# A change to a kernel

A Trainium2 kernel in raw Bass. Each change is traced through the code before it is run; then its result is given, and at the end why.

## The inputs

From the reference program:

~~~python
kernel_name = 'mk_gps_d1_gnn_r16_01db31'
~~~

The reference program's inputs, by name, type and shape:

~~~text
x: float32 [3125, 256]
src: int32 [53125]
dst: int32 [53125]
edge_weight: float32 [53125]
L0_gnn_W: float32 [256, 256]
L0_gnn_b: float32 [256]
L0_mix_Wq: float32 [256, 256]
L0_mix_Wk: float32 [256, 256]
L0_mix_Wv: float32 [256, 256]
L0_mix_Wm: float32 [256, 256]
L0_mix_W1: float32 [512, 512]
L0_mix_W2: float32 [512, 256]
L0_mix_g1: float32 [256]
L0_mix_b1: float32 [256]
L0_mix_g2: float32 [256]
L0_mix_b2: float32 [256]
L0_ffn_gate_w: float32 [256, 16]
L0_ffn_gate_b: float32 [16]
L0_ffn_w1: float32 [16, 256, 512]
L0_ffn_w2: float32 [16, 256, 512]
L0_ffn_w3: float32 [16, 512, 256]
~~~

## The kernel

This version passes the check below. Parts that the changes do not touch are left out, as marked.

~~~python
import math
from contextlib import ExitStack
import concourse.bass as bass
from concourse import mybir
ALU = mybir.AluOpType
ACT = mybir.ActivationFunctionType
F32 = mybir.dt.float32
BF16 = mybir.dt.bfloat16
I32 = mybir.dt.int32
AX = mybir.AxisListType.X
DVE = (mybir.EngineType.DVE,)
PE = (mybir.EngineType.PE,)
# ... lines 13 to 18 left out
def gps_layer(nc, x, src, dst, edge_weight, gnn_W, gnn_b, Wq, Wk, Wv, Wm, W1, W2, g1, b1, g2, b2,
# ... lines 20 to 26 left out
    NG = 13
    COLS = -(-E // P)
    GE = COLS // NG
    GT = GE
    LAST_ROW = E - (P - 1) * COLS
    BINS = NT
    CROSS = BINS - 1
    STEPS = GT + CROSS
    FIELDS = 7
    LOW = 64
    CH = 8
    CHUNKS = GE // CH
    GC = 4
    EVEN = P - 16
    ROUND = LAST // 16 * 16
# ... lines 42 to 48 stand in the diff
    UNITS = GT // 2 + PAIRS
    HID = W1.shape[1]
# ... lines 51 to 53 left out
    EHC = EH // P
# ... lines 55 to 58 left out
    assert NG == (NT + 1) // 2 and NT == U * TURNS and GE * NG == COLS and 0 < LAST_ROW <= COLS and ETILES % WS == 0
    assert N <= LOW * LOW
    assert NT % YS == 1 and NT // YS == 6 and 2 * KC * HID == 2 * YS * C and GE % CH == 0 and GT % GC == 0 and CROSS % 2 == 0 and CROSS <= 32 and GT % BATCH == 0 and CROSS % BATCH == 0
# ... lines 62 to 64 left out
    with ExitStack() as ctx:
        def sb(name, shape, dt=F32):
            return ctx.enter_context(nc.sbuf_tensor(name, shape, dt))
        def sem(name):
            return ctx.enter_context(nc.semaphore(name))
# ... lines 70 to 77 left out
        before = sb("before", [P, P])
        after = sb("after", [P, P])
# ... lines 80 to 114 left out
        assert CROSS == 3 * BATCH and 5 * COLS <= CROSS * P
# ... lines 116 to 119 left out
        pieces = sb("pieces", [P, COLS // 2, FIELDS, 2], BF16)
        piece = [pieces[:, :, f, :] for f in range(FIELDS)]
# ... lines 122 to 143 left out
        ends = sb("ends", [BINS, 1])
# ... lines 145 to 147 left out
        tile_no = sb("tile_no", [GT, 1])
        listT = sb("listT", [GT, P])
        met_first = sb("met_first", [GT, CROSS])
# ... lines 151 to 153 left out
        parts = sb("parts", [P, 3, GT])
# ... lines 155 to 204 left out
        psum = ctx.enter_context(nc.psum_tensor("psum", [P, 8 * 512], F32))
        bank = [psum[:, i * 512:(i + 1) * 512] for i in range(8)]
        cross_before, ends_col, ends_row, bins_of_tiles, in_order = (
            bank[7][:, 0:BINS], bank[7][0:BINS, 32:33], bank[7][0:GT, 40:40 + BINS], bank[7][:, 72:72 + GT],
            bank[7][:, 104:104 + FIELDS * GT])
        turned_list, picked_list = bank[7][0:GT, 352:352 + P], bank[7][:, 480:480 + CROSS]
        edges_padded, edges_loaded, weights_loaded, first_weights, zero_pad = sem("edges_padded"), sem("edges_loaded"), sem("weights_loaded"), sem("first_weights"), sem("zero_pad")
        gnn_loaded, late_weights = sem("gnn_loaded"), sem("late_weights")
        consts_ready, var_ready, std_ready, xn_ready, y_stored = sem("consts_ready"), sem("var_ready"), sem("std_ready"), sem("xn_ready"), [sem(f"y_stored{h}") for h in range(2)]
        x_loaded = [sem(f"x_loaded{i}") for i in range(TURNS)]
        gnn_turned, gnnT_ready = sem("gnn_turned"), sem("gnnT_ready")
        xn_turned, xnT_kept, y_made, y_kept, k_made, k_exp, k_ready = (
# ... lines 217 to 223 stand in the diff
        list_kept, list_turned, listT_kept, list_picked, picks_kept = (
            sem("list_kept"), sem("list_turned"), sem("listT_kept"), sem("list_picked"), sem("picks_kept"))
        gathered = [[sem(f"gathered{h}_{q}") for q in range(GT // GC)] for h in range(2)]
        slot_hot_ready = sem("slot_hot_ready")
        d_q, d_exp, d_elu, d_att, d_msg = sem("d_q"), sem("d_exp"), sem("d_elu"), sem("d_att"), sem("d_msg")
        d_msgT, d_msgT_kept, d_merged, d_n1 = sem("d_msgT"), sem("d_msgT_kept"), sem("d_merged"), sem("d_n1")
        d_n1T, d_n1T_kept, d_hidden, d_relu, d_down, d_down_read = (
            sem("d_n1T"), sem("d_n1T_kept"), sem("d_hidden"), sem("d_relu"), sem("d_down"), sem("d_down_read"))
        d_var, d_std = [sem(f"d_var{n}") for n in range(2)], [sem(f"d_std{n}") for n in range(2)]
        n3_ready, n3_stored, n3_turned, n3T_kept, gated, gate_made, gate_kept = sem("n3_ready"), sem("n3_stored"), sem("n3_turned"), sem("n3T_kept"), sem("gated"), sem("gate_made"), sem("gate_kept")
        logits_neg, exp_ready, choice_counts, choice_prefix, slots_ready = sem("logits_neg"), sem("exp_ready"), sem("choice_counts"), sem("choice_prefix"), sem("slots_ready")
        etiles_made, row_numbers, tile_numbers = sem("etiles_made"), sem("row_numbers"), sem("tile_numbers")
        places_made, tokens_summed, tokens_ready = sem("places_made"), sem("tokens_summed"), sem("tokens_ready")
        e_weights = [sem(f"e_weights{s}") for s in range(WS)]
        e_rows = [sem(f"e_rows{s}") for s in range(WS)]
        e_turned, e_feat, e_h1, e_h2, e_silu, e_hidden, e_out, e_out_sb = (
            sem("e_turned"), sem("e_feat"), sem("e_h1"), sem("e_h2"), sem("e_silu"), sem("e_hidden"), sem("e_out"), sem("e_out_sb"))
        e_saved = [sem(f"e_saved{s}") for s in range(WS)]
        chosen_back, out_ready, out_written = [sem(f"chosen_back{i}") for i in range(TURNS)], sem("out_ready"), sem("out_written")
        def pair_of(i):
            return list(range(2 * i, min(2 * i + 2, NT)))
# ... lines 245 to 258 left out
        def _(sp):
# ... lines 260 to 313 left out
            up, down = ((e_w1, ew1, KC), (e_w2, ew2, KC)), ((e_w3, ew3, EHC),)
# ... lines 315 to 352 left out
        def _(act):
            act.sem_inc(e_silu, 2)
            act.wait_ge(consts_ready, 1)
            def x_roots(i):
                own = slice(i % TURNS * U, (i % TURNS + 1) * U)
                act.wait_ge(var_ready, i + 1)
                act.activation(x_root[:, 0, own], x_stat[:, own, 7], ACT.Sqrt, bias=epsc[:, 0:1]).then_inc(std_ready, 1)
            def cross_hot(g, b):
                act.wait_ge(picks_kept, g + 1)
                if g >= 1:
                    act.wait_ge(met, (g - 1) * STEPS + GT + (b + 1) * BATCH)
                its = slice(b * BATCH, (b + 1) * BATCH)
                for j in range(BATCH):
                    act.activation(cross_hots[:, b * BATCH + j, :], iota[:, :], ACT.Abs, bias=picked[g % 2][:, b * BATCH + j:b * BATCH + j + 1])
                act.drain()
                act.activation(cross_hots[:, its, :], cross_hots[:, its, :], ACT.Relu, scale=-1.0, bias=1.0).then_inc(cross_hot_ready, 1)
            def first_scaled(i):
# ... lines 370 to 373 left out
                last.then_inc(d_n1, 1)
            def keep_list(g):
                act.wait_ge(list_turned, g + 1)
                act.activation(listT[:, :], turned_list, ACT.Copy).then_inc(listT_kept, 1)
# ... lines 378 to 395 left out
            def exp_keys(t):
# ... lines 397 to 401 left out
                act.activation(k_neg[:, t % KC, :], k_neg[:, t % KC, :], ACT.Exp, scale=-1.0).then_inc(k_exp, 1)
# ... lines 403 to 415 left out
            act.preload_act_table(ACT.Exp)
            for t in range(NT):
                exp_keys(t)
                if t == 13:
                    keep_list(0)
            def query_exp(i):
                act.wait_ge(d_q, i + 1)
                w = KC * len(pair_of(i)) * P
                act.activation(q_neg[:, 0:w], bank[5][:, 0:w], ACT.Relu, scale=-1.0)
                act.drain()
                act.activation(q_neg[:, 0:w], q_neg[:, 0:w], ACT.Exp, scale=-1.0).then_inc(d_exp, 1)
            def message_turned(i):
                act.wait_ge(d_msgT, i + 1)
                w = len(pair_of(i)) * P
                act.activation(feat[:, :, 0:w], bank[4][:, 0:KC * w].rearrange("p (k c) -> p k c", k=KC), ACT.Copy).then_inc(d_msgT_kept, 1)
            def std(n, i):
                act.wait_ge(d_var[n], i + 1)
                w = len(pair_of(i))
                act.activation(stat[:, n, 0:w, 8], stat[:, n, 0:w, 7], ACT.Sqrt, bias=epsc[:, 0:1]).then_inc(d_std[n], 1)
            def n1_turned(i):
                act.wait_ge(d_n1T, i + 1)
                w = len(pair_of(i)) * P
# ... lines 438 to 441 left out
            def hidden_relu(i, half):
                act.wait_ge(d_hidden, 2 * i + half + 1)
                w = len(pair_of(i)) * P
                act.activation(relu_h[:, 2 * half:2 * half + 2, 0:w], bank[5 + half][:, 0:2 * w].rearrange("p (m c) -> p m c", m=2),
                               ACT.Relu).then_inc(d_relu, 1)
            def scale_rows(g, q):
                h = g % 2
                act.wait_ge(gathered[h][q], 16 * GC * (g // 2 + 1))
                for t in range(q * GC, (q + 1) * GC):
                    last = act.activation(rows[h][:, t, :], rows[h][:, t, :], ACT.Copy, scale=weight[h][:, t:t + 1])
                last.then_inc(scaled, 1)
            scale_rows(0, 0)
            act.wait_ge(xk_added, NT)
            act.activation(XK[:, :, :], bank[5][:, :].rearrange("p (k c) -> p k c", k=KC), ACT.Copy).then_inc(xk_ready, 1)
            scale_rows(0, 1)
            query_exp(0)
            act.preload_act_table(ACT.Sqrt)
            act.wait_ge(weights_loaded, 16 * 8)
            for g in range(NG):
                more = g + 1 < NG
                if g == 0:
                    scale_rows(0, 2)
                    keep_list(1)
                    scale_rows(0, 3)
                    message_turned(0)
                    scale_rows(0, 4)
                    std(0, 0)
                    first_scaled(0)
                    scale_rows(0, 5)
# ... lines 471 to 505 stand in the diff
                    act.wait_ge(gate_made, t // 4 - 1)
                act.activation(n3T[:, t % 8, :], bank[t % 4][:, 0:C], ACT.Copy).then_inc(n3T_kept, 1)
# ... lines 508 to 524 left out
            act.preload_act_table(ACT.Exp)
            act.wait_ge(logits_neg, 1)
            act.activation(logits[:, :, :], logits[:, :, :], ACT.Exp).then_inc(exp_ready, 1)
# ... lines 528 to 530 left out
            act.preload_act_table(ACT.Silu)
# ... lines 532 to 539 left out
        def _(pool):
# ... lines 541 to 563 left out
            pool.iota(tile_no[:, :], [[0, 1]], base=0, channel_multiplier=1, allow_small_or_imprecise_dtypes=True)
# ... lines 565 to 586 left out
            def gather(g):
                h = g % 2
                pool.wait_ge(list_ready, g + 1)
# ... lines 590 to 593 left out
                for t in range(GT):
                    if g == 0:
                        pool.wait_ge(xk_added, min(9 + t // 2, NT))
                    if g >= 1 and (g - 1) * STEPS + STEPS * t // GT > 0:
                        pool.wait_ge(met, (g - 1) * STEPS + STEPS * t // GT)
# ... lines 599 to 602 left out
            for g in range(NG):
# ... lines 604 to 621 left out
        def _(pe):
            for s in (e_turned, e_h1, e_h2, e_out):
                pe.sem_inc(s, 2)
# ... lines 625 to 631 stand in the diff
                pe.matmul(ends_row, ones[:, 0:GT], count_end, start=True, stop=True)
                pe.matmul(ends_col, count_end, ones[:, 0:1], start=True, stop=True).then_inc(prefix_ready, 1)
            def reorder(g, k):
                pe.wait_ge(record_ready, g * CHUNKS + k + 1)
                pe.wait_ge(slot_hot_ready, g * CHUNKS + k + 1)
                if k == 0:
                    pe.matmul(bins_of_tiles, ones[0:BINS, :], meets[:, :], start=True, stop=True)
                for c in range(CH):
                    last = pe.matmul(in_order, in_slot[k % 2][:, c // 2, :, c % 2], record[k % 2][:, c // 2, :, :, c % 2].rearrange("p f t -> p (f t)"),
                                     start=(k == 0 and c == 0), stop=(k == CHUNKS - 1 and c == CH - 1))
# ... lines 642 to 647 stand in the diff
                pe.wait_ge(list_ready, g + 1)
                pe.matmul(picked_list, listT[:, :], met_first[:, :], start=True, stop=True)\
                    .then_inc(list_picked, 1)
# ... lines 651 to 689 left out
            prefix(0)
            pe.wait_ge(first_weights, 32)
            pe.wait_ge(y_kept, NT)
            for t in range(NT + 3):
# ... lines 694 to 697 left out
                if t in (4, 6, 8, 10):
                    reorder(0, (t - 4) // 2)
                if t == 13:
                    turn_list(0)
                if t == 15:
                    pick_list(0)
                if t == 17:
                    prefix(1)
                if t in (22, 23, 25, 27):
                    reorder(1, (22, 23, 25, 27).index(t))
# ... lines 708 to 716 left out
            def query(i):
                w = len(pair_of(i)) * P
                if i >= 1:
                    pe.wait_ge(d_relu, 2 * i - 1)
                for m in range(KC):
                    for k in range(KC):
                        last = pe.matmul(bank[5][:, m * w:(m + 1) * w], wq[:, k, m * P:(m + 1) * P], xnT[:, k, 2 * i * P:2 * i * P + w],
                                         start=(k == 0), stop=(k == KC - 1))
                last.then_inc(d_q, 1)
            def attend(i):
                w = len(pair_of(i)) * P
# ... lines 728 to 732 left out
                for j in range(len(pair_of(i))):
# ... lines 734 to 737 left out
            def turn_tok(i, produced, done):
                w = len(pair_of(i)) * P
                pe.wait_ge(produced, i + 1)
                if i >= 1:
                    pe.wait_ge(d_down_read, 2 * i)
                for j in range(len(pair_of(i))):
                    for k in range(KC):
                        last = pe.transpose(bank[4][:, k * w + j * P:k * w + (j + 1) * P], tok[:, j, k * P:(k + 1) * P], ident[:, :])
                last.then_inc(done, 1)
            def merge(i):
                pe.wait_ge(d_msgT_kept, i + 1)
                if i == 0:
                    pe.wait_ge(late_weights, 48)
                for j in range(len(pair_of(i))):
                    for k in range(KC):
                        last = pe.matmul(bank[5][:, j * C:(j + 1) * C], feat[:, k, j * P:(j + 1) * P], wm[:, k, :],
                                         start=(k == 0), stop=(k == KC - 1))
                last.then_inc(d_merged, 1)
            def hidden(i, m):
                w = len(pair_of(i)) * P
# ... lines 758 to 765 left out
            def down(i, j):
                if j == 0:
                    pe.wait_ge(d_relu, 2 * i + 2)
                for k in range(HC):
                    last = pe.matmul(bank[4][:, j * C:(j + 1) * C], relu_h[:, k, j * P:(j + 1) * P], w2[:, k, :],
# ... lines 771 to 816 stand in the diff
                _, row_of = nc.values_load_multi_w_load_instructions(
                    cross_row[h][0:1, :], engines=PE, min_val=0, max_val=GT - 1,
                    skip_runtime_bounds_check_because="tiles are clipped when the list is made")
                pe.sem_inc(rows_named, 1)
                for t in range(GT):
                    if t % GC == 0:
                        pe.wait_ge(scaled, (g * GT + t) // GC + 1)
                    if t % BATCH == 0:
                        pe.wait_ge(hot_ready, (g * GT + t) // BATCH + 1)
                    if t % 2 == 0 and g * UNITS + t // 2 >= RING:
# ... lines 827 to 833 stand in the diff
                        pe.wait_ge(cross_hot_ready, (g * CROSS + b) // BATCH + 1)
                    if b % 2 == 0:
                        pe.wait_ge(evicted, evictions_before(g, unit))
# ... lines 837 to 843 stand in the diff
                add_up(g)
            def turn_n3(t):
# ... lines 846 to 936 left out
        def _(dve):
# ... lines 938 to 961 left out
            def mark_bins(g):
                dve.tensor_tensor(in_bin[:, :, :], edges_of(bin_b, g).unsqueeze(1).to_broadcast([P, BINS, GE]),
# ... lines 964 to 1006 stand in the diff
                own = pieces[:, first:first + CH // 2, :, :].rearrange("p a f b -> p (a f) b")
                tiles = in_tile[:, :, :, :].rearrange("p a t b -> p a (t b)")
                dve.tensor_tensor(record[k % 2][:, :, :, :, :].rearrange("p a f t b -> p a f (t b)"),
                                  tiles.unsqueeze(2).to_broadcast([P, CH // 2, FIELDS, 2 * GT]),
                                  own.unsqueeze(2).to_broadcast([P, CH // 2 * FIELDS, GT, 2]), ALU.mult).then_inc(record_ready, 1)
            def mark_slots(g, k):
                if g * CHUNKS + k >= 2:
                    dve.wait_ge(reordered, g * CHUNKS + k - 1)
                whole = [P, CH // 2, P, 2]
                two = place_b[:, 1, k * CH:(k + 1) * CH].rearrange("p (a b) -> p a b", b=2)
# ... lines 1017 to 1032 stand in the diff
                dve.tensor_copy(bin_of[h][:, :], bins_of_tiles[0:1, :])
# ... lines 1034 to 1059 stand in the diff
                    skip_runtime_bounds_check_because="a tile's first edge lies in a bin")
                return its_bin
            def keep_picked(g):
                dve.wait_ge(list_picked, g + 1)
                dve.tensor_tensor(picked[g % 2][:, :], bin_base[:, :], picked_list, ALU.subtract).then_inc(picks_kept, 1)
# ... lines 1065 to 1118 left out
            keep_picked(0)
# ... lines 1120 to 1132 left out
            def hot_batch(g, t):
                first = (g * GT + t) % HOTS
                dve.tensor_tensor(hot[:, first:first + BATCH, :], iota[:, :].unsqueeze(1).to_broadcast([P, BATCH, P]),
                                  node_in_bin[g % 2][:, t:t + BATCH].unsqueeze(2).to_broadcast([P, BATCH, P]), ALU.is_equal).then_inc(hot_ready, 1)
            def evict_row(g, t, its_bin):
                own = agg[:, bass.ds(its_bin, 1), :].rearrange("p t c -> p (t c)")
                dve.wait_ge(met, g * STEPS + (t | 1) + 1)
                dve.wait_ge(evicted, g * EVICTS + t)
                dve.tensor_tensor(own, bank_of(g, t // 2)[:, (t % 2) * C:(t % 2 + 1) * C], own, ALU.add).then_inc(evicted, 1)
            def evict_pair(g, a):
                own = agg[:, 2 * a + 1:2 * a + 3, :].rearrange("p t c -> p (t c)")
                dve.wait_ge(met, g * STEPS + GT + 2 * a + 2)
                dve.wait_ge(evicted, g * EVICTS + GT + a)
                dve.tensor_tensor(own, bank_of(g, GT // 2 + a), own, ALU.add).then_inc(evicted, 1)
            def keys_and_values():
# ... lines 1148 to 1157 left out
            def query_elu(i):
                w = KC * len(pair_of(i)) * P
                dve.wait_ge(d_exp, i + 1)
                dve.scalar_tensor_tensor(q_elu[:, 0:w], bank[5][:, 0:w], 0.0, q_neg[:, 0:w], ALU.max, ALU.add).then_inc(d_elu, 1)
            def message_sums(i):
                n = len(pair_of(i))
                dve.wait_ge(d_att, i + 1)
# ... lines 1165 to 1175 stand in the diff
                for m in range(KC):
                    last = dve.scalar_tensor_tensor(
# ... lines 1178 to 1180 left out
                if j == len(pair_of(i)) - 1:
                    last.then_inc(d_msg, 1)
            def pair_stats(n, i, produced, b):
                dve.wait_ge(produced, i + 1)
# ... lines 1185 to 1191 stand in the diff
            def pair_root(n, i):
# ... lines 1193 to 1312 stand in the diff
            its_bin = first_bins
            for g in range(NG):
# ... lines 1315 to 1345 left out
            for c, chosen in ((0, hot1), (1, hot2)):
# ... lines 1347 to 1354 left out
                dve.tensor_tensor(chosen, iota_e, wide_of(pick), ALU.is_equal)
# ... lines 1356 to 1489 left out
            for i in range(TURNS):
                dve.wait_ge(chosen_back[i], 16 if i < TURNS - 1 else 48)
                for c in range(2):
                    for j in range(U):
                        t = i * U + j
                        done = dve.scalar_tensor_tensor(agg[:, t, :], backs[i][:, c, j, :], gates[:, c, t:t + 1], agg[:, t, :], ALU.mult, ALU.add)
# ... lines 1496 to 1519 left out
~~~

## The check

Each version is built for the chip and then run in the instruction-level simulator with its race detector on. The run must end, and the outputs must be finite and agree with the reference within bounds. A version can fail by a data race, a semaphore race, a deadlock, NaN or inf, wrong values, a read of memory that it has not written, or a refusal by the build. The simulator fills memory that was never written with NaN and refuses most reads of bytes that still belong to an earlier tile.

## Change 1, to the kernel above

~~~diff
--- before.py
+++ after.py
@@ -42,7 +42,6 @@
     YS = 4
     BATCH = 8
     HOTS = 2 * BATCH
-    LEAD = 6
     PAIRS = CROSS // 2
     EVICTS = GT + PAIRS
     RING = 4
@@ -217,7 +216,7 @@
             sem("xn_turned"), sem("xnT_kept"), sem("y_made"), sem("y_kept"), sem("k_made"), sem("k_exp"), sem("k_ready"))
         xk_added, keys_summed, xk_ready, kv_made, kvd_ready = sem("xk_added"), sem("keys_summed"), sem("xk_ready"), sem("kv_made"), sem("kvd_ready")
         base_ready, biases_loaded = sem("base_ready"), sem("biases_loaded")
-        counts_ready, prefix_ready, record_ready, reordered, list_ready = sem("counts_ready"), sem("prefix_ready"), sem("record_ready"), sem("reordered"), sem("list_ready")
+        counts_ready, prefix_ready, prefix_kept, record_ready, reordered, list_ready = sem("counts_ready"), sem("prefix_ready"), sem("prefix_kept"), sem("record_ready"), sem("reordered"), sem("list_ready")
         hot_ready, met, evicted, rows_named = sem("hot_ready"), sem("met"), sem("evicted"), sem("rows_named")
         scaled = sem("scaled")
         cross_hot_ready, d_root = sem("cross_hot_ready"), sem("d_root")
@@ -471,35 +470,45 @@
                     n1_turned(0)
                     scale_rows(0, 6)
                     scale_rows(0, 7)
-                if g >= 1:
-                    scale_rows(g, 6)
+                    cross_hot(0, 0)
+                    scale_rows(1, 0)
+                    cross_hot(0, 1)
+                    hidden_relu(0, 0)
+                    scale_rows(1, 1)
+                    scale_rows(1, 2)
+                    cross_hot(0, 2)
+                    hidden_relu(0, 1)
+                    act.preload_act_table(ACT.Exp)
+                    query_exp(1)
+                    act.preload_act_table(ACT.Sqrt)
+                    std(1, 0)
+                else:
+                    message_turned(g)
+                    if more:
+                        keep_list(g + 1)
                     scale_rows(g, 7)
+                    cross_hot(g, 0)
                     std(0, g)
-                if g >= 1 and more:
-                    keep_list(g + 1)
-                if g >= 1:
+                    if more:
+                        scale_rows(g + 1, 0)
                     first_scaled(g)
+                    if more:
+                        scale_rows(g + 1, 1)
                     n1_turned(g)
-                cross_hot(g, 0)
+                    cross_hot(g, 1)
+                    hidden_relu(g, 0)
+                    if more:
+                        act.preload_act_table(ACT.Exp)
+                        query_exp(g + 1)
+                        act.preload_act_table(ACT.Sqrt)
+                    hidden_relu(g, 1)
+                    cross_hot(g, 2)
+                    if more:
+                        scale_rows(g + 1, 2)
+                    std(1, g)
                 if more:
-                    scale_rows(g + 1, 0)
-                cross_hot(g, 1)
-                hidden_relu(g, 0)
-                if more:
-                    scale_rows(g + 1, 1)
-                    scale_rows(g + 1, 2)
-                cross_hot(g, 2)
-                hidden_relu(g, 1)
-                if more:
-                    act.preload_act_table(ACT.Exp)
-                    query_exp(g + 1)
-                    act.preload_act_table(ACT.Sqrt)
-                std(1, g)
-                if more:
-                    scale_rows(g + 1, 3)
-                    scale_rows(g + 1, 4)
-                    scale_rows(g + 1, 5)
-                    message_turned(g + 1)
+                    for q in (3, 4, 5, 6):
+                        scale_rows(g + 1, q)
             def turned(t):
                 act.wait_ge(n3_turned, t + 1)
                 if t >= 8 and t % 4 == 0:
@@ -625,7 +634,9 @@
             pe.wait_ge(consts_ready, 1)
             def prefix(g):
                 pe.wait_ge(counts_ready, g + 1)
-                if g >= 1:
+                if g >= 3:
+                    pe.wait_ge(list_kept, g)
+                elif g >= 1:
                     pe.wait_ge(picks_kept, g)
                 pe.matmul(cross_before, before[:, :], count_end, start=True, stop=False)
                 pe.matmul(cross_before, after[:, :], count_begin, start=False, stop=True)
@@ -642,6 +653,8 @@
                 last.then_inc(reordered, 1)
             def turn_list(g):
                 pe.wait_ge(list_kept, g + 1)
+                if 2 <= g < NG - 1:
+                    pe.wait_ge(prefix_kept, g + 2)
                 pe.transpose(turned_list, node[g % 2], ident[:, :]).then_inc(list_turned, 1)
             def pick_list(g):
                 pe.wait_ge(listT_kept, g + 1)
@@ -771,46 +784,71 @@
                                      start=(k == 0), stop=(k == HC - 1))
                 if j == len(pair_of(i)) - 1:
                     last.then_inc(d_down, 1)
+            def beside_first(step):
+                if step == 3:
+                    attend(0)
+                if step == 4:
+                    turn_list(1)
+                if step == 9:
+                    turn_tok(0, d_msg, d_msgT)
+                if step == 12:
+                    merge(0)
+                if step == 13:
+                    pick_list(1)
+                if step == 19:
+                    turn_tok(0, d_n1, d_n1T)
+                if step == 20:
+                    prefix(2)
+                if step == 21:
+                    hidden(0, 0)
+                if step == 22:
+                    hidden(0, 2)
+                if step == 23:
+                    hidden(0, 1)
+                if step == 25:
+                    query(1)
+                if step == 29:
+                    hidden(0, 3)
+                if step == 34:
+                    down(0, 0)
+                if step == 35:
+                    down(0, 1)
+                if step == 49:
+                    attend(1)
+                if step in (33, 40, 46, 54):
+                    reorder(2, (33, 40, 46, 54).index(step))
             def beside(g, step):
                 sorts, more = g + 2 < NG, g + 1 < NG
-                if g == 0 and step == 3:
-                    attend(0)
-                if step == (9 if g == 0 else 1):
+                if step == 0 and sorts:
+                    prefix(g + 2)
+                if step == 3:
                     turn_tok(g, d_msg, d_msgT)
                 if step == 4 and more:
                     turn_list(g + 1)
-                if step == (12 if g == 0 else 5):
+                if step == 7:
                     merge(g)
-                if step == 13 and more:
+                if step == 9 and more:
                     pick_list(g + 1)
-                if step == (19 if g == 0 else 15):
+                if step == 19:
                     turn_tok(g, d_n1, d_n1T)
-                if step == (21 if g == 0 else 19):
+                if step == 22:
                     hidden(g, 0)
-                if step == 20 and sorts:
-                    prefix(g + 2)
-                if step == (23 if g == 0 else 21):
+                if step == 23:
                     hidden(g, 1)
-                if step == 22:
+                if step == 25:
                     hidden(g, 2)
-                if step == 25 and more:
+                if step == 26 and more:
                     query(g + 1)
-                if step == 29:
+                if step == 28:
                     hidden(g, 3)
-                if step == 33 and sorts:
-                    reorder(g + 2, 0)
+                if step in (20, 24, 29, 32) and sorts:
+                    reorder(g + 2, (20, 24, 29, 32).index(step))
                 if step == 34:
                     down(g, 0)
                 if step == 35 and len(pair_of(g)) == 2:
                     down(g, 1)
-                if step == 40 and sorts:
-                    reorder(g + 2, 1)
-                if step == 46 and sorts:
-                    reorder(g + 2, 2)
-                if step == 49 and more:
+                if step == 40 and more:
                     attend(g + 1)
-                if step == 54 and sorts:
-                    reorder(g + 2, 3)
             def add_up(g):
                 h = g % 2
                 pe.wait_ge(list_ready, g + 1)
@@ -827,7 +865,10 @@
                         pe.wait_ge(evicted, evictions_before(g, t // 2))
                     pe.matmul(bank_of(g, t // 2)[:, (t % 2) * C:(t % 2 + 1) * C], hot[:, (g * GT + t) % HOTS, :], rows[h][:, t, :],
                               start=True, stop=True).then_inc(met, 1)
-                    beside(g, t)
+                    if g == 0:
+                        beside_first(t)
+                    else:
+                        beside(g, t)
                 for b in range(CROSS):
                     unit = GT // 2 + b // 2
                     if b % BATCH == 0:
@@ -837,7 +878,10 @@
                     pe.matmul(bank_of(g, unit)[:, (b % 2) * C:(b % 2 + 1) * C], cross_hots[:, b, :],
                               rows[h][:, bass.ds(row_of[b], 1), :].rearrange("p t c -> p (t c)"),
                               start=True, stop=True).then_inc(met, 1)
-                    beside(g, GT + b)
+                    if g == 0:
+                        beside_first(GT + b)
+                    else:
+                        beside(g, GT + b)
             pe.wait_ge(weights_loaded, 16 * 8)
             query(0)
             for g in range(NG):
@@ -964,43 +1008,45 @@
                                   bin_no[:, :, :], ALU.is_equal)
             def count_marks(g):
                 flat = in_bin[:, :, :].rearrange("p b c -> p (b c)")
-                dve.drain()
                 dve.tensor_tensor_scan(count[:, 1:1 + BINS * GE], flat, flat, 0.0, ALU.add, ALU.max).then_inc(counts_ready, 1)
             places = count[:, 1:1 + BINS * GE].rearrange("p (b c) -> p b c", c=GE)
             def add_prefix(g):
                 dve.wait_ge(prefix_ready, g + 1)
                 dve.scalar_tensor_tensor(places, cross_before.unsqueeze(2).to_broadcast([P, BINS, GE]), -1.0, places,
                                          ALU.add, ALU.add)
-                dve.tensor_copy(ends[:, :], ends_col)
+                dve.tensor_copy(ends[:, :], ends_col).then_inc(prefix_kept, 1)
             def mask_places(g):
-                dve.drain()
                 dve.tensor_tensor(places, places, in_bin[:, :, :], ALU.mult)
                 dve.tensor_scalar(meets[:, :], tile_start[:, :], ends[:, 0:1], None, ALU.is_ge)
             def sum_places(g):
-                dve.drain()
                 with nc.allow_low_precision(reason="each sum is one whole number and zeros"):
                     dve.tensor_reduce(place_i[:, 0, :], places.rearrange("p b c -> p c b"), AX, ALU.add)
             def split_places(g):
-                dve.drain()
                 dve.tensor_scalar(place_i[:, 1, :], place_i[:, 0, :], 7, None, ALU.arith_shift_right)
                 dve.tensor_scalar(place_i[:, 2, :], place_i[:, 0, :], P - 1, None, ALU.bitwise_and)
-                dve.drain()
+            def keep_places(g):
                 dve.tensor_copy(place_b[:, :, :], place_i[:, 1:3, :])
             def count_bins(g):
                 mark_bins(g)
+                dve.drain()
                 count_marks(g)
             def find_places(g):
-                for part in (add_prefix, mask_places, sum_places, split_places):
-                    part(g)
+                add_prefix(g)
+                dve.drain()
+                mask_places(g)
+                dve.drain()
+                sum_places(g)
+                dve.drain()
+                split_places(g)
+                dve.drain()
+                keep_places(g)
             def mark_tiles(g, k):
                 own = slice(k * CH, (k + 1) * CH)
-                dve.drain()
                 whole = [P, CH // 2, GT, 2]
                 two = place_b[:, 0, own].rearrange("p (a b) -> p a b", b=2)
                 dve.tensor_tensor(in_tile[:, :, :, :], two.unsqueeze(2).to_broadcast(whole), tile_of[:, :, :].unsqueeze(1).to_broadcast(whole),
                                   ALU.is_equal)
             def make_record(g, k):
-                dve.drain()
                 if g * CHUNKS + k >= 2:
                     dve.wait_ge(reordered, g * CHUNKS + k - 1)
                 first = (g * GE + k * CH) // 2
@@ -1017,16 +1063,18 @@
                 dve.tensor_tensor(in_slot[k % 2][:, :, :, :], two.unsqueeze(2).to_broadcast(whole), slot_no[:, :, :].unsqueeze(1).to_broadcast(whole),
                                   ALU.is_equal).then_inc(slot_hot_ready, 1)
             def make_records(g, k):
+                dve.drain()
                 mark_tiles(g, k)
                 mark_slots(g, k)
+                dve.drain()
                 make_record(g, k)
+            in_fields = in_order.rearrange("p (f t) -> p f t", f=FIELDS)
+            def read_parts(g):
+                dve.wait_ge(reordered, (g + 1) * CHUNKS)
+                dve.tensor_copy(parts[:, :, :], in_fields[:, 1:FIELDS:2, :])
             def read_list(g):
                 h = g % 2
-                dve.wait_ge(reordered, (g + 1) * CHUNKS)
-                dve.drain()
-                part = in_order.rearrange("p (f t) -> p f t", f=FIELDS)
-                dve.tensor_copy(parts[:, :, :], part[:, 1:FIELDS:2, :])
-                dve.drain()
+                part = in_fields
                 dve.tensor_tensor(node[h], part[:, 0, :], parts[:, 0, :], ALU.add)
                 dve.tensor_tensor(gather_i[h][:, :], part[:, 2, :], parts[:, 1, :], ALU.add)
                 dve.tensor_tensor(weight[h], part[:, 4, :], parts[:, 2, :], ALU.add)
@@ -1034,26 +1082,33 @@
                 dve.tensor_copy(start_i[:, 0, :], ends_row[:, 0:CROSS])
             def place_list(g):
                 h = g % 2
-                dve.drain()
                 dve.tensor_tensor(weight[h], in_order[:, 6 * GT:7 * GT], weight[h], ALU.add)
                 dve.scalar_tensor_tensor(node_in_bin[h][:, :], bins_of_tiles, -float(P), node[h], ALU.mult, ALU.add)\
                     .then_inc(list_kept, 1)
                 dve.tensor_scalar(start_i[:, 1, :], start_i[:, 0, :], 7, None, ALU.arith_shift_right)
                 dve.tensor_scalar(start_i[:, 2, :], start_i[:, 0, :], P - 1, None, ALU.bitwise_and)
             def clip_starts(g):
-                dve.drain()
                 dve.tensor_scalar(start_i[:, 2, :], start_i[:, 2, :], 0.0, float(GT), ALU.is_equal, ALU.mult)
                 dve.tensor_scalar(cross_row[g % 2][:, :], start_i[0:1, 1, :], float(GT - 1), None, ALU.min)
             def drop_whole(g):
-                dve.drain()
                 dve.tensor_tensor(start_i[:, 3, :], start_i[:, 1, :], start_i[:, 2, :], ALU.max)
             def mark_starts(g):
-                dve.drain()
-                dve.tensor_scalar(met_first[:, :], start_i[:, 3, :], tile_no[:, 0:1], None, ALU.is_equal)
-                dve.drain().then_inc(list_ready, 1)
+                dve.tensor_scalar(met_first[:, :], start_i[:, 3, :], tile_no[:, 0:1], None, ALU.is_equal).then_inc(list_ready, 1)
+            def end_list(g):
+                dve.drain()
+                clip_starts(g)
+                dve.drain()
+                drop_whole(g)
+                dve.drain()
+                mark_starts(g)
             def make_list(g):
-                for part in (read_list, place_list, clip_starts, drop_whole, mark_starts):
-                    part(g)
+                dve.drain()
+                read_parts(g)
+                dve.drain()
+                read_list(g)
+                dve.drain()
+                place_list(g)
+                end_list(g)
             def bins_named(g):
                 _, its_bin = nc.values_load_multi_w_load_instructions(
                     bin_of[g % 2][0:1, :], engines=DVE, min_val=0, max_val=BINS - 1,
@@ -1165,11 +1220,10 @@
                 for j in range(n):
                     both = bank[5 + j][:, 0:KC * (P + HPC)].rearrange("p (m c) -> p m c", m=KC)
                     dve.tensor_scalar(tiny[:, j, 0:KC * HPC].rearrange("p (m a) -> p m a", m=KC), both[:, :, P:P + HPC], ATT_EPS, None, ALU.add)
-                dve.drain()
+            def message_shares(i):
+                n = len(pair_of(i))
                 dve.reciprocal(tiny[:, 2:2 + n, 0:KC * HPC], tiny[:, 0:n, 0:KC * HPC])
             def message(i, j):
-                if j == 0:
-                    dve.drain()
                 if j >= len(pair_of(i)):
                     return
                 both = bank[5 + j][:, 0:KC * (P + HPC)].rearrange("p (m c) -> p m c", m=KC)
@@ -1185,7 +1239,6 @@
                 for j in range(len(pair_of(i))):
                     dve.bn_stats(stat[:, n, j, 0:6], bank[b][:, j * C:(j + 1) * C])
             def pair_moments(n, i):
-                dve.drain()
                 for j in range(len(pair_of(i))):
                     last = dve.bn_aggr(stat[:, n, j, 6:8], stat[:, n, j, 0:6])
                 last.then_inc(d_var[n], 1)
@@ -1193,120 +1246,188 @@
                 w = len(pair_of(i))
                 dve.wait_ge(d_std[n], i + 1)
                 dve.reciprocal(stat[:, n, 0:w, 9], stat[:, n, 0:w, 8])
-                dve.drain()
             def first_root(i):
                 pair_root(0, i)
+                dve.drain()
                 w = len(pair_of(i))
                 dve.scalar_tensor_tensor(stat[:, 0, 0:w, 10], stat[:, 0, 0:w, 6], -1.0, stat[:, 0, 0:w, 9], ALU.mult, ALU.mult).then_inc(d_root, 1)
             def centre(i, j):
-                if j == 0:
-                    pair_root(1, i)
                 if j < len(pair_of(i)):
                     dve.scalar_tensor_tensor(tok[:, j, :], bank[4][:, j * C:(j + 1) * C], stat[:, 1, j, 6:7], g2r[:, :],
                                              ALU.subtract, ALU.mult).then_inc(d_down_read, 1)
             def add_dense(i, j):
                 if j < len(pair_of(i)):
                     t = 2 * i + j
-                    dve.drain()
                     dve.scalar_tensor_tensor(agg[:, t, :], tok[:, j, :], stat[:, 1, j, 9:10], agg[:, t, :], ALU.mult, ALU.add)
+            def beside_first(step):
+                if step == 1:
+                    keys_and_values()
+                    query_elu(0)
+                if step == 4:
+                    message_sums(0)
+                    dve.drain()
+                    message_shares(0)
+                    dve.drain()
+                if step in (5, 6):
+                    message(0, step - 5)
+                if step == 11:
+                    mark_bins(2)
+                    keep_picked(1)
+                if step == 13:
+                    dve.drain()
+                    count_marks(2)
+                    pair_stats(0, 0, d_merged, 5)
+                if step == 14:
+                    dve.drain()
+                    pair_moments(0, 0)
+                if step == 16:
+                    first_root(0)
+                if step == 17:
+                    add_prefix(2)
+                if step == 18:
+                    dve.drain()
+                    mask_places(2)
+                if step == 19:
+                    dve.drain()
+                    sum_places(2)
+                if step == 20:
+                    dve.drain()
+                    split_places(2)
+                    dve.drain()
+                    keep_places(2)
+                if step in (21, 27, 31, 37):
+                    dve.drain()
+                    mark_tiles(2, (21, 27, 31, 37).index(step))
+                if step in (24, 30, 36, 43):
+                    dve.drain()
+                    make_record(2, (24, 30, 36, 43).index(step))
+                if step in (26, 29, 38, 44):
+                    mark_slots(2, (26, 29, 38, 44).index(step))
+                if step == 36:
+                    pair_stats(1, 0, d_down, 4)
+                if step == 37:
+                    dve.drain()
+                    pair_moments(1, 0)
+                if step == 39:
+                    query_elu(1)
+                if step == 40:
+                    mark_bins(3)
+                if step == 42:
+                    pair_root(1, 0)
+                    centre(0, 0)
+                if step == 43:
+                    centre(0, 1)
+                if step == 45:
+                    dve.drain()
+                    add_dense(0, 0)
+                    add_dense(0, 1)
+                    dve.drain()
+                if step == 47:
+                    count_marks(3)
+                if step == 50:
+                    hot_batch(1, 0)
+                    message_sums(1)
+                    dve.drain()
+                    message_shares(1)
+                if step == 51:
+                    dve.drain()
+                    message(1, 0)
+                if step == 53:
+                    message(1, 1)
+                if step == 54:
+                    read_parts(2)
+                    dve.drain()
+                    read_list(2)
+                if step == 55:
+                    dve.drain()
+                    place_list(2)
+                    end_list(2)
                     dve.drain()
             def beside(g, step):
-                sorts, more = g + 2 < NG, g + 1 < NG
-                if g == 0:
-                    if step == 1:
-                        keys_and_values()
-                        query_elu(0)
-                    if step == 4:
-                        message_sums(0)
-                    if step in (5, 6):
-                        message(0, step - 5)
-                if g >= 1 and step == 0 and more:
-                    clip_starts(g + 1)
-                if g >= 1 and step == 2 and more:
-                    drop_whole(g + 1)
-                if g >= 1 and step == 3 and more:
-                    mark_starts(g + 1)
-                if step == (13 if g == 0 else 4):
+                sorts, more, counts = g + 2 < NG, g + 1 < NG, g + 3 < NG
+                if step == 0 and sorts:
+                    add_prefix(g + 2)
+                if step == 2 and sorts:
+                    mask_places(g + 2)
+                if step == 4 and sorts:
+                    sum_places(g + 2)
+                if step == 6 and sorts:
+                    split_places(g + 2)
+                if step == 8 and sorts:
+                    keep_places(g + 2)
+                if step == 9:
                     pair_stats(0, g, d_merged, 5)
-                if step == (14 if g == 0 else 5):
+                if step in (10, 14, 19, 23) and sorts:
+                    mark_tiles(g + 2, (10, 14, 19, 23).index(step))
+                if step == 11:
                     pair_moments(0, g)
-                if step == (16 if g == 0 else 7):
-                    first_root(g)
-                if step == 11 and sorts:
-                    mark_bins(g + 2)
                 if step == 11 and more:
                     keep_picked(g + 1)
-                if step == 13 and sorts:
-                    count_marks(g + 2)
-                if step == 17 and sorts:
-                    add_prefix(g + 2)
-                if step == 18 and sorts:
-                    mask_places(g + 2)
-                if step == 19 and sorts:
-                    sum_places(g + 2)
-                if step == 20 and sorts:
-                    split_places(g + 2)
-                if step == 21 and sorts:
-                    mark_tiles(g + 2, 0)
-                if step == 24 and sorts:
-                    make_record(g + 2, 0)
-                if step == 26 and sorts:
-                    mark_slots(g + 2, 0)
-                if step == 27 and sorts:
-                    mark_tiles(g + 2, 1)
-                if step == 29 and sorts:
-                    mark_slots(g + 2, 1)
-                if step == 30 and sorts:
-                    make_record(g + 2, 1)
-                if step == 31 and sorts:
-                    mark_tiles(g + 2, 2)
-                if step == 36 and sorts:
-                    make_record(g + 2, 2)
-                if step == 36:
+                if step in (12, 16, 21, 25) and sorts:
+                    make_record(g + 2, (12, 16, 21, 25).index(step))
+                if step in (13, 18, 22, 26) and sorts:
+                    mark_slots(g + 2, (13, 18, 22, 26).index(step))
+                if step == 15:
+                    first_root(g)
+                if step == 28 and more:
+                    hot_batch(g + 1, 0)
+                if step == 30 and counts:
+                    mark_bins(g + 3)
+                if step == 33 and counts:
+                    count_marks(g + 3)
+                if step == 35 and more:
+                    query_elu(g + 1)
+                if step == 35 and sorts:
+                    read_parts(g + 2)
+                if step == 37:
                     pair_stats(1, g, d_down, 4)
-                if step == 37 and sorts:
-                    mark_tiles(g + 2, 3)
-                if step == 38 and sorts:
-                    mark_slots(g + 2, 2)
-                if step == 37:
+                if step == 39 and sorts:
+                    read_list(g + 2)
+                if step == 41:
                     pair_moments(1, g)
-                if step == 39 and more:
-                    query_elu(g + 1)
-                if step == 42:
+                if step == 43 and sorts:
+                    place_list(g + 2)
+                if step == 43 and more:
+                    message_sums(g + 1)
+                if step == 45:
                     centre(g, 0)
-                if step == 43 and sorts:
-                    make_record(g + 2, 3)
-                if step == 44 and sorts:
-                    mark_slots(g + 2, 3)
-                if step == 43:
+                    pair_root(1, g)
+                if step == 47 and sorts:
+                    clip_starts(g + 2)
+                if step == 47 and more:
+                    message_shares(g + 1)
+                if step == 47:
                     centre(g, 1)
-                if step == 45:
-                    add_dense(g, 0)
-                if step == 48:
-                    add_dense(g, 1)
-                if step == 50 and more:
-                    message_sums(g + 1)
-                if step == 51 and more:
+                if step in (49, 51):
+                    meets_pair = 2 * g + (step - 49) // 2 in range(step - 32, step - 28)
+                    if meets_pair:
+                        dve.drain()
+                    add_dense(g, (step - 49) // 2)
+                    if meets_pair:
+                        dve.drain()
+                if step == 51 and sorts:
+                    drop_whole(g + 2)
+                if step == 53 and more:
                     message(g + 1, 0)
-                if step == 53 and more:
+                if step == 55 and more:
                     message(g + 1, 1)
-                if step == 54 and sorts:
-                    read_list(g + 2)
                 if step == 55 and sorts:
-                    place_list(g + 2)
+                    mark_starts(g + 2)
             def add_up(g, its_bin):
                 if g == 0:
                     hot_batch(0, 0)
                 for step in range(STEPS):
-                    ahead = g * STEPS + step + LEAD
-                    if ahead % BATCH == 0 and ahead < NG * STEPS and ahead % STEPS < GT:
-                        hot_batch(ahead // STEPS, ahead % STEPS)
+                    if step in (2, 8, 18):
+                        hot_batch(g, 8 * (2, 8, 18).index(step) + 8)
                     if step < GT:
                         evict_row(g, step, its_bin[step])
                     elif step % 2 == 1:
                         evict_pair(g, (step - GT) // 2)
-                    beside(g, step)
-                    if g + 1 < NG and step == 34:
+                    if g == 0:
+                        beside_first(step)
+                    else:
+                        beside(g, step)
+                    if g + 1 < NG and step == GT + 1:
                         its_bin = bins_named(g + 1)
                 return its_bin
             dve.wait_ge(base_ready, 1)
~~~

### Trace

1. Hunks, in order.
- `LEAD` goes; semaphore `prefix_kept` is added.
- ACT: group 0 keeps its own order; groups g>=1 get a new one (`message_turned`, `keep_list`, `scale_rows(g, 7)`, `cross_hot`, `std` and so on).
- PE: `prefix(g)` for g>=3 waits on `list_kept` instead of `picks_kept`; `turn_list` for 2<=g<12 waits on `prefix_kept`; `beside_first` is split from `beside`, with new steps.
- DVE: drains leave the helpers `count_marks`, `mask_places`, `sum_places`, `split_places`, `mark_tiles`, `make_record`, `read_list`, `place_list`, `clip_starts`, `drop_whole`, `mark_starts`, `message_sums`, `message`, `pair_moments`, `pair_root`, `add_dense` and move to callers; `list_ready` sits on `mark_starts`.
- DVE `beside(g)` is rescheduled and almost free of drains; hot batches come at steps 2, 8, 18 and 28; `bins_named` comes at step 33.

2. Constants. BATCH=8 and `CROSS == 3 * BATCH` give CROSS=24, NT=25, NG=13. The step lists and hot batches 8, 16, 24 fit GT=32, so STEPS=56, PAIRS=12, EVICTS=44, CHUNKS=4.

3. What replaces the drains? `evict_row` has `dve.wait_ge(evicted, g * EVICTS + t)`, so the evict at step t starts after that of t-1 finished. Work in beside(t-2) was issued before evict(t-1). The Trainium skill calls the VectorE queue strict FIFO, and says a semaphore removes the same-engine read-after-write hazard. Up to step 31, producer to consumer therefore needs two steps. Past 32, evicts occur on odd steps only: evict_pair at s+4 waits for that of s+2, which follows beside(s). The distance needed there is four.

4. Row-phase chains for g>=1. `add_prefix` 0, `mask_places` 2, `sum_places` 4, `split_places` 6, `keep_places` 8, `mark_tiles` 10: each gap is two. Tiles 10/14/19/23 feed records 12/16/21/25, two each. `pair_stats` 9 to `pair_moments` 11 is two. `first_root` at 15 has its own drain after `pair_root`. `mark_bins` 30 to `count_marks` 33: evict_pair at 33 waits for g*44+32, row 31, which follows beside(30). All close.

5. Cross-phase chains. `read_parts` 35, `read_list` 39, `place_list` 43, `clip_starts` 47, `drop_whole` 51, `mark_starts` 55: four each. `pair_stats` 37, `pair_moments` 41, `centre` 45. `pair_root` at 45 feeds `add_dense` at 49; `centre` 47 feeds `add_dense` 51. `message_sums` 43, `message_shares` 47, `message` 53 and 55. All are at least four.

6. Can `add_dense` collide on `agg` with an eviction? At 49, evict_pair(a=8) is in flight on bins 17, 18 and the next, at 51, takes 19, 20. `range(step - 32, step - 28)` is 17..20, with a drain on both sides. At 51 the bins are 19..22 and the range is 19..22. The pair at 47 was waited for by the one at 49, and the one at 53 waits for 51, issued after the add at 49. Exact.

7. Hot slots, HOTS=16. Batch 16 at step 8 overwrites tiles 0..7; `evict_row(7)` has waited for `met` g*56+8. Batch 24 at step 18 overwrites 8..15, after met 18. Batch (g+1, 0) at step 28 overwrites 16..23, after met 30. For its hot slots, PE at tile 8, 16, 24 needs DVE only at steps 2, 8, 18. Group 0 issues its (1, 0) at step 50. No overwrite and no cycle here.

8. Bank 7, group g>=1. `prefix(g+2)` at PE step 0 waits for `list_kept` g+2, made by `place_list(g+1)` at step 43 of the previous group, whose last bank 7 read carries that increment. For g=1 it is 3, from `place_list(2)` at step 55 of `beside_first`. `counts_ready` g+3 comes from step 33 of group g-1 (47 in group 0). `keep_picked(g)` also came earlier on DVE.
`add_prefix(g+2)` then reads bank 7. The next PE write is `turn_list(g+1)`, which waits for `prefix_kept` (g+1)+2 = g+3, exactly the count after `add_prefix(g+2)`. List 12 has no prefix 13 and is excluded by `g < NG - 1`.
ACT `keep_list(g+1)` precedes `pick_list` through `listT_kept`; DVE `keep_picked(g+1)` at 11 precedes `mark_slots` at 13, which `reorder(g+2, 0)` awaits.

9. Does another start flag cut the accumulation in `in_order`? A first matmul clears written bits of the whole bank on the 32-partition quadrants it writes, per the Trainium skill. Reorders are at 20, 24, 29, 32; prefix is at 0, turn_list at 4, pick_list at 9. Nothing falls between. In group 0 the reorders at 33..54 follow the prefix at 20. Closed.

10. Reorder waits. Chunk 0 at PE 20 needs DVE 12 and 13; record k=2 at DVE 21 needs `reordered` (g+2)*4+1, from PE 20. Chunk 1 at 24 needs 16 and 18; record k=3 at 25 needs PE 24. Chunks 2 and 3 at 29 and 32 need 22 and 26. `read_parts` at 35 needs PE 32. No cycle.

11. ACT against PE and DVE, g=1. `message_turned` needs `turn_tok` at PE 3, which needs `d_msg` from DVE 55 and `d_down_read` from 45/47 of the previous group (43 and earlier in group 0). `keep_list` needs PE 4. Tiles 0..27 were scaled before this: `scale_rows(g, 6)` needs pool at met (g-1)*56+47, and PE step 46 there needs nothing later from ACT. `std(0)` needs DVE 11, and `keep_picked` there needs PE 9, which needs `keep_list`, already issued.
`first_scaled` needs DVE 15; PE 19 needs `first_scaled`; PE 22 needs `n1_turned`. `query` at 26 needs `d_relu` 2g+1 from `hidden_relu(g, 0)`, before `query_exp` in ACT order. PE 34 needs `hidden_relu(g, 1)`; step 48 needs `cross_hot(g, 2)`, which waits only for `picks_kept` and group g-1's met. DVE 35 needs `query_exp`, PE 40 needs `d_elu`, DVE 43 needs PE 40. `pair_root` at 45 needs `std(1, g)`, which needs moments at 41. Group 12 skips the `more` parts. No cycle.

12. Are list buffers overwritten too early? `read_list(g+2)` at 39 writes `weight[g % 2]`, `gather_i` and `bin_of`. `scale_rows(g, 7)` and the gathers precede PE tile 28, and DVE has met 38. `node_in_bin` is rewritten at 43, after the last hot batch of g at 18. `cross_row[g % 2]` at 47 follows cross matmuls that already used `row_of`. `met_first` at 55 follows `pick_list(g+1)`. `tok` is rewritten by `message` at 53/55, after `add_dense` at 49/51.

13. Group 0 and startup. `beside_first` restores the drains: 4, 13, 14, 18 to 21, the tile and record steps, 45, 50, 51, 54, 55. `mark_bins(3)` at 40 is drained at 43 and 45 before `count_marks(3)` at 47. `make_list` drains before each part. Startup calls and any further use of `LEAD` lie in lines left out; the verdict does not rest on them.

14. Weighing. No failing interleaving was found. The riskiest new access is the drain-free reads in `beside`, closed by `dve.wait_ge(evicted, ...)` with gaps of two and four; next is bank 7 at step 0, closed by `list_kept` and `prefix_kept`. The forecast is a pass, with the residual risk in the density of hazards and the unseen lines.

Verdict before the run: it passes the check (chance of passing: 80 in 100).

### Result

The version passed the check. It also gave the right result on a Trainium2 chip.

## Why change 1 passed

A near version failed with a data race:

~~~text
PsumBankConflict: PSUM bank conflict (core 0): DVE READ(psum) and the earlier PE WRITE(psum) both use PSUM bank 7, partitions 0-31, and nothing orders them: the earlier instruction is PE instruction #447 and engine DVE is only synchronized with PE instructions through #439.
Prior Instruction I-5202 :  PE Matmult wait:S[list_kept]>=3 out=[dt.float32@psum_set+3936:[[4096, 32], [1, 128]]] in=[dt.float32@ident_set:[[128, 128], [1, 128]], dt.float32@listed0_set:[[64, 128], [1, 32]]] start_tensor_calc=True stop_tensor_calc=True is_transpose=True tile_size=(128, 32) tile_position=(0, 0)  update:S[list_turned]++1
[cut]
~~~

From that version to this one:

~~~diff
--- before.py
+++ after.py
@@ -217,5 +217,5 @@
         xk_added, keys_summed, xk_ready, kv_made, kvd_ready = sem("xk_added"), sem("keys_summed"), sem("xk_ready"), sem("kv_made"), sem("kvd_ready")
         base_ready, biases_loaded = sem("base_ready"), sem("biases_loaded")
-        counts_ready, prefix_ready, record_ready, reordered, list_ready = sem("counts_ready"), sem("prefix_ready"), sem("record_ready"), sem("reordered"), sem("list_ready")
+        counts_ready, prefix_ready, prefix_kept, record_ready, reordered, list_ready = sem("counts_ready"), sem("prefix_ready"), sem("prefix_kept"), sem("record_ready"), sem("reordered"), sem("list_ready")
         hot_ready, met, evicted, rows_named = sem("hot_ready"), sem("met"), sem("evicted"), sem("rows_named")
         scaled = sem("scaled")
@@ -654,4 +654,6 @@
             def turn_list(g):
                 pe.wait_ge(list_kept, g + 1)
+                if 2 <= g < NG - 1:
+                    pe.wait_ge(prefix_kept, g + 2)
                 pe.transpose(turned_list, node[g % 2], ident[:, :]).then_inc(list_turned, 1)
             def pick_list(g):
@@ -1013,5 +1015,5 @@
                 dve.scalar_tensor_tensor(places, cross_before.unsqueeze(2).to_broadcast([P, BINS, GE]), -1.0, places,
                                          ALU.add, ALU.add)
-                dve.tensor_copy(ends[:, :], ends_col)
+                dve.tensor_copy(ends[:, :], ends_col).then_inc(prefix_kept, 1)
             def mask_places(g):
                 dve.tensor_tensor(places, places, in_bin[:, :, :], ALU.mult)
@@ -1398,5 +1400,5 @@
                     centre(g, 1)
                 if step in (49, 51):
-                    meets_pair = 2 * g + (step - 49) // 2 in range(step - 31, step - 27)
+                    meets_pair = 2 * g + (step - 49) // 2 in range(step - 32, step - 28)
                     if meets_pair:
                         dve.drain()
~~~

The likeliest place to break is bank 7 at the head of each group from 1 to 10, the groups g>=1 that still sort a list. PE issues `prefix(g + 2)` at step 0 and `turn_list(g + 1)` at step 4, and DVE must read `cross_before` and `ends_col` in between. `turn_list` waited only for `list_kept`. For list 2 that is 3, already reached by `place_list(2)` at step 55 of group 0, so it says nothing of `add_prefix(3)`, which comes later.

The near version shows this. Its message names the PE transpose with `wait:S[list_kept]>=3`, which updates `list_turned`, in bank 7 against a DVE read. The DVE instruction is not named; it is likely one of the two reads in `add_prefix(3)`.

In the passing version the `ends_col` copy carries `.then_inc(prefix_kept, 1)`, and `turn_list` adds `pe.wait_ge(prefix_kept, g + 2)` for `2 <= g < NG - 1`. For list 2 that is 4, the count after `add_prefix(0)` to `add_prefix(3)`. The deciding rule is that two engines on the same bank and quadrant must be ordered even at different columns. The message applies it by bank and partitions, and the Trainium skill's PSUM page states it for disjoint columns too.

In `beside`, for g>=1, most of the removed drains are replaced by `dve.wait_ge(evicted, ...)`: gaps of two steps among rows, four between odd steps among pairs. `first_root` and the `add_dense` calls that meet a pair keep drains. The last hunk of the repair concerns those calls and not the fault in the message: at step 51 of group 9 the dense add is on bin 19, which the pair at 51 also takes, and the near version's range of 20 to 23 left it without a drain.

The trace in hindsight. The forecast was right. Step 8 decided it: it found the step 0 to step 4 window in bank 7 and matched `prefix_kept` g+3 to `add_prefix(g+2)`. Steps 3 to 6 recount correctly.

Step 12 understates one number: "DVE has met 38". At step 39 `evict_pair` has a=3 and waits for g*56+32+6+2, that is 40 within the group; 38 is the wait at step 37. The conclusion stands. Step 11 is false in one number for its g=1: that `d_msg` comes from `message(1, 1)` at step 53 of `beside_first`, and step 55 holds only for later groups. Its conclusion stands too.

Step 11 rests partly on left-out lines: the waits in `first_scaled`, `attend` and `hidden` are not printed. Step 13 leaves the startup calls and any further use of `LEAD` open. The result settles both doubts for this program.

To carry over. When a schedule change moves a PSUM read and another engine's next write to the same bank close together, check that the writer waits, directly or through other waits, on a count raised by that very read or by a later compute instruction or drain of the reading engine, not on one reached a group earlier.
